# Early prefetch of the first node chunks into the idle accumulator memory, with the row pass, its load and store schedule, and one GpSimd gate adjusted

A Trainium2 kernel in raw Bass, reviewed for correctness before it was run.

## The reference

~~~python
import numpy as np
import jax
import jax.numpy as jnp
def _softmax(x, axis=-1):
    return jax.nn.softmax(x, axis=axis)
def _gelu(x):
    return jax.nn.gelu(x, approximate=True)
def _silu(x):
    return jax.nn.silu(x)
def _sigmoid(x):
    return jax.nn.sigmoid(x)
def _layernorm(x, axis=-1, eps=1e-05):
    m = jnp.mean(x, axis=axis, keepdims=True)
    v = jnp.var(x, axis=axis, keepdims=True)
    return (x - m) / jnp.sqrt(v + eps)
def _scatter_add(tgt, idx, src, axis=0):
    return tgt.at[idx].add(src)
def _segment_sum(src, seg, n):
    return jax.ops.segment_sum(src, seg, n)
kernel_name = 'mk_gnn_ffn_d1_gnn_r8_cf3b71'
def setup_inputs(seed: int=0):
    np.random.seed(seed)
    _w = jnp.asarray
    def _rec_inputs():
        import jax
        import jax.numpy as jnp
        _gk = jax.random.key(seed)
        x = -0.0002117 + 1 * jax.random.normal(jax.random.fold_in(_gk, 1), (12500, 256), jnp.float32)
        _s = jax.random.randint(jax.random.fold_in(_gk, 2), (100000,), 0, 12500, jnp.int32)
        _d = jax.random.randint(jax.random.fold_in(_gk, 3), (100000,), 0, 12500, jnp.int32)
        _loop = jnp.arange(12500, dtype=jnp.int32)
        src = jnp.concatenate([_s, _d, _loop])
        dst = jnp.concatenate([_d, _s, _loop])
        _o = jnp.argsort(dst, stable=True)
        src = src[_o]
        dst = dst[_o]
        return (x, src, dst)
    x, src, dst = _rec_inputs()
    def _L0_gnn_setup():
        import jax, jax.numpy as jnp
        import numpy as np
        N_NODES = 12500
        N_EDGES = 200000
        IN_CH = 256
        OUT_CH = 256
        BN_EPS = 1e-05
        def gcn_conv(x, W, b, src, dst, n_nodes):
            loop = jnp.arange(n_nodes)
            s = jnp.concatenate([src, loop])
            d = jnp.concatenate([dst, loop])
            ones = jnp.ones(s.shape[0], dtype=x.dtype)
            deg = jax.ops.segment_sum(ones, d, num_segments=n_nodes)
            dinv = jnp.where(deg > 0, jax.lax.rsqrt(deg), 0.0)
            norm = dinv[s] * dinv[d]
            xw = x @ W
            msg = xw[s] * norm[:, None]
            out = jax.ops.segment_sum(msg, d, num_segments=n_nodes)
            return out + b
        def batch_norm(x, gamma, beta):
            mean = jnp.mean(x, axis=0)
            var = jnp.mean(jnp.square(x - mean), axis=0)
            return (x - mean) * jax.lax.rsqrt(var + BN_EPS) * gamma + beta
        key = jax.random.key(seed)
        ks = jax.random.split(key, 8)
        x = jax.random.normal(ks[0], (N_NODES, IN_CH), dtype=jnp.float32)
        edge_index = jax.random.randint(ks[1], (2, N_EDGES), 0, N_NODES, dtype=jnp.int32)
        s1 = 1.0 / np.sqrt(IN_CH)
        s2 = 1.0 / np.sqrt(OUT_CH)
        W1 = jax.random.uniform(ks[2], (IN_CH, OUT_CH), jnp.float32, -s1, s1)
        b1 = jnp.zeros((OUT_CH,), jnp.float32)
        W2 = jax.random.uniform(ks[3], (OUT_CH, OUT_CH), jnp.float32, -s2, s2)
        b2 = jnp.zeros((OUT_CH,), jnp.float32)
        gamma1 = jnp.ones((OUT_CH,), jnp.float32)
        beta1 = jnp.zeros((OUT_CH,), jnp.float32)
        gamma2 = jnp.ones((OUT_CH,), jnp.float32)
        beta2 = jnp.zeros((OUT_CH,), jnp.float32)
        return {'x': x, 'edge_index': edge_index, 'W1': W1, 'b1': b1, 'W2': W2, 'b2': b2, 'gamma1': gamma1, 'beta1': beta1, 'gamma2': gamma2, 'beta2': beta2}
    _L0_gnn_all = _L0_gnn_setup()
    _L0_gnn_in = {k: v for k, v in _L0_gnn_all.items() if k in ('W1', 'b1', 'W2', 'b2', 'gamma1', 'beta1', 'gamma2', 'beta2')}
    del _L0_gnn_all
    def _L0_ffn_setup():
        import jax, jax.numpy as jnp
        import numpy as np
        E, D, H, TOP_K = (6, 256, 256, 2)
        ROUTER_H = D // 2
        key = jax.random.key(seed)
        ks = jax.random.split(key, 12)
        s = 1.0 / np.sqrt(D)
        sh = 1.0 / np.sqrt(H)
        sr = 1.0 / np.sqrt(ROUTER_H)
        return {'features': jax.random.normal(ks[0], (8, 512, D), dtype=jnp.float32), 'router_w1': jax.random.uniform(ks[1], (D, ROUTER_H), jnp.float32, -s, s), 'router_b1': jnp.zeros((ROUTER_H,), jnp.float32), 'router_w2': jax.random.uniform(ks[2], (ROUTER_H, E), jnp.float32, -sr, sr), 'router_b2': jnp.zeros((E,), jnp.float32), 'expert_w1': jax.random.uniform(ks[3], (E, D, H), jnp.float32, -s, s), 'expert_b1': jnp.zeros((E, H), jnp.float32), 'expert_w2': jax.random.uniform(ks[4], (E, H, H), jnp.float32, -sh, sh), 'expert_b2': jnp.zeros((E, H), jnp.float32), 'expert_w3': jax.random.uniform(ks[5], (E, H, D), jnp.float32, -sh, sh), 'expert_b3': jnp.zeros((E, D), jnp.float32)}
    _L0_ffn_all = _L0_ffn_setup()
    _L0_ffn_in = {k: v for k, v in _L0_ffn_all.items() if k in ('router_w1', 'router_b1', 'router_w2', 'router_b2', 'expert_w1', 'expert_b1', 'expert_w2', 'expert_b2', 'expert_w3', 'expert_b3')}
    del _L0_ffn_all
    return {'x': x, 'src': src, 'dst': dst, 'L0_gnn_W1': _L0_gnn_in['W1'], 'L0_gnn_b1': _L0_gnn_in['b1'], 'L0_gnn_W2': _L0_gnn_in['W2'], 'L0_gnn_b2': _L0_gnn_in['b2'], 'L0_gnn_gamma1': _L0_gnn_in['gamma1'], 'L0_gnn_beta1': _L0_gnn_in['beta1'], 'L0_gnn_gamma2': _L0_gnn_in['gamma2'], 'L0_gnn_beta2': _L0_gnn_in['beta2'], 'L0_ffn_router_w1': _L0_ffn_in['router_w1'], 'L0_ffn_router_b1': _L0_ffn_in['router_b1'], 'L0_ffn_router_w2': _L0_ffn_in['router_w2'], 'L0_ffn_router_b2': _L0_ffn_in['router_b2'], 'L0_ffn_expert_w1': _L0_ffn_in['expert_w1'], 'L0_ffn_expert_b1': _L0_ffn_in['expert_b1'], 'L0_ffn_expert_w2': _L0_ffn_in['expert_w2'], 'L0_ffn_expert_b2': _L0_ffn_in['expert_b2'], 'L0_ffn_expert_w3': _L0_ffn_in['expert_w3'], 'L0_ffn_expert_b3': _L0_ffn_in['expert_b3']}
def reference(x, src, dst, L0_gnn_W1, L0_gnn_b1, L0_gnn_W2, L0_gnn_b2, L0_gnn_gamma1, L0_gnn_beta1, L0_gnn_gamma2, L0_gnn_beta2, L0_ffn_router_w1, L0_ffn_router_b1, L0_ffn_router_w2, L0_ffn_router_b2, L0_ffn_expert_w1, L0_ffn_expert_b1, L0_ffn_expert_w2, L0_ffn_expert_b2, L0_ffn_expert_w3, L0_ffn_expert_b3):
    import jax
    import jax.numpy as jnp
    def _L0_gnn_ref(x, edge_index, W1, b1, W2, b2, gamma1, beta1, gamma2, beta2):
        import jax, jax.numpy as jnp
        import numpy as np
        N_NODES = 12500
        N_EDGES = 200000
        IN_CH = 256
        OUT_CH = 256
        BN_EPS = 1e-05
        def gcn_conv(x, W, b, src, dst, n_nodes):
            loop = jnp.arange(n_nodes)
            s = jnp.concatenate([src, loop])
            d = jnp.concatenate([dst, loop])
            ones = jnp.ones(s.shape[0], dtype=x.dtype)
            deg = jax.ops.segment_sum(ones, d, num_segments=n_nodes)
            dinv = jnp.where(deg > 0, jax.lax.rsqrt(deg), 0.0)
            norm = dinv[s] * dinv[d]
            xw = x @ W
            msg = xw[s] * norm[:, None]
            out = jax.ops.segment_sum(msg, d, num_segments=n_nodes)
            return out + b
        def batch_norm(x, gamma, beta):
            mean = jnp.mean(x, axis=0)
            var = jnp.mean(jnp.square(x - mean), axis=0)
            return (x - mean) * jax.lax.rsqrt(var + BN_EPS) * gamma + beta
        src, dst = (edge_index[0], edge_index[1])
        identity = x
        out = gcn_conv(x, W1, b1, src, dst, N_NODES)
        out = jax.nn.relu(batch_norm(out, gamma1, beta1))
        out = gcn_conv(out, W2, b2, src, dst, N_NODES)
        out = batch_norm(out, gamma2, beta2)
        out = jax.nn.relu(out + identity)
        return out
    def _L0_ffn_ref(features, router_w1, router_b1, router_w2, router_b2, expert_w1, expert_b1, expert_w2, expert_b2, expert_w3, expert_b3):
        import jax, jax.numpy as jnp
        import numpy as np
        E, D, H, TOP_K = (6, 256, 256, 2)
        ROUTER_H = D // 2
        rh = jax.nn.relu(features @ router_w1 + router_b1)
        expert_logits = jax.nn.softmax(rh @ router_w2 + router_b2, axis=-1)
        top_w, top_i = jax.lax.top_k(expert_logits, TOP_K)
        routing_weights = jax.nn.softmax(top_w, axis=-1)
        h1 = jax.nn.relu(jnp.einsum('bsd,edh->bseh', features, expert_w1) + expert_b1)
        h2 = jax.nn.relu(jnp.einsum('bseh,ehf->bsef', h1, expert_w2) + expert_b2)
        expert_out = jnp.einsum('bsef,efo->bseo', h2, expert_w3) + expert_b3
        sel = jnp.take_along_axis(expert_out, top_i[:, :, :, None], axis=2)
        combined = jnp.sum(sel * routing_weights[..., None], axis=2)
        return combined
    edge_index = jnp.stack([src, dst])
    x = x + _L0_gnn_ref(_layernorm(x, axis=-1), edge_index, L0_gnn_W1, L0_gnn_b1, L0_gnn_W2, L0_gnn_b2, L0_gnn_gamma1, L0_gnn_beta1, L0_gnn_gamma2, L0_gnn_beta2)
    x = x + _L0_ffn_ref(_layernorm(x, axis=-1)[None], L0_ffn_router_w1, L0_ffn_router_b1, L0_ffn_router_w2, L0_ffn_router_b2, L0_ffn_expert_w1, L0_ffn_expert_b1, L0_ffn_expert_w2, L0_ffn_expert_b2, L0_ffn_expert_w3, L0_ffn_expert_b3)[0]
    return x
_drawn_inputs = setup_inputs
def setup_inputs(seed=0):
    import zlib
    import numpy as np
    out = dict(_drawn_inputs(seed))
    spreads = {'L0_gnn_b1': (0.0, 0.8),
     'L0_gnn_b2': (0.0, 0.8),
     'L0_gnn_gamma1': (1.0, 0.2),
     'L0_gnn_beta1': (0.0, 0.1),
     'L0_gnn_gamma2': (1.0, 0.2),
     'L0_gnn_beta2': (0.0, 0.1),
     'L0_ffn_router_b1': (0.0, 0.363),
     'L0_ffn_router_b2': (0.0, 0.1),
     'L0_ffn_expert_b1': (0.0, 0.8),
     'L0_ffn_expert_b2': (0.0, 0.497),
     'L0_ffn_expert_b3': (0.0, 0.1)}
    factors = {}
    for name, (base, spread) in spreads.items():
        noise = np.random.default_rng([zlib.crc32(name.encode()), seed]).standard_normal(out[name].shape)
        drawn = base * np.exp(spread * noise) if base else spread * noise
        out[name] = jnp.asarray(drawn.astype(out[name].dtype))
    for name, factor in factors.items():
        out[name] = (out[name] * factor).astype(out[name].dtype)
    return out
~~~

## The kernel before

This version passed the check below.

Parts that the change does not touch are left out, as marked.

~~~python
from contextlib import ExitStack
import numpy as np
import concourse.bass as bass
from concourse import mybir
F32 = mybir.dt.float32
BF16 = mybir.dt.bfloat16
I32 = mybir.dt.int32
U32 = mybir.dt.uint32
ALU = mybir.AluOpType
ACT = mybir.ActivationFunctionType
AX = mybir.AxisListType
RMAX = bass.bass_isa.ReduceOp.max
RADD = bass.bass_isa.ReduceOp.add
P = 128
RB = 112
BPC = 4
CH = RB * BPC
EC = P
CPG = 8
GE = EC * CPG
WIN = 128
GWIN = 256
DCH = 16
TB = 2
TOK = P * TB
RING = 4
SLOTS = RING * CPG
STAGE = 16
QUAD = 4
STAGE_BUFS = 4
BIG = float(1 << 20)
EPS = 1e-5
def sizes(n_nodes, n_edges):
# ... lines 34 to 39 left out
    return n_chunks, n_groups, n_tables, stride
def wait(eng, sem, value):
    if not isinstance(value, int) or value > 0:
        eng.wait_ge(sem, value)
def hold(eng):
    eng.nop(nofuse=True)
class Chain:
    def __init__(self, eng, sem):
        self.eng, self.sem, self.base, self.n = eng, sem, 0, 0
    def begin(self, base):
        self.base, self.n = base, 0
    def step(self, instruction):
        self.n += 1
        instruction.then_inc(self.sem, 1)
        self.eng.wait_ge(self.sem, self.base + self.n)
def gnn_moe(nc, N, E, x, src, dst, W1, b1, W2, b2, gamma1, beta1, gamma2, beta2,
            rw1, rb1, rw2, rb2, ew1, eb1, ew2, eb2, ew3, eb3, out):
    D = x.shape[1]
    KH = D // P
    NX = ew1.shape[0]
    NCH, NG, NT, STRIDE = sizes(N, E)
    STRIDES = NG // STRIDE
    NPAD = NCH * CH
    NBLK = NCH * BPC
    NW = -(-NPAD // GWIN)
    WIDTH = max(NPAD, NW * GWIN)
    WMAX = NPAD - WIN
    TG = min(NT * P, NG + 16)
    TAIL = N - (NCH - 1) * CH
    PAIRS = NCH // 2
    LOW = P // 4
    NHI = NPAD // LOW
    HALF = NHI // 2
    DSTEPS = NG * CPG // DCH
    DBUF, DBASE = 4, 2
    HWIN = 12
    NBASE = DSTEPS // DBASE
    LEAD = 2
    TABLE_BANKS = NT * GE // 512
    BASE_GROUPS = NG // NBASE
    LATE = 4 * min(2, NCH // 12, WIDTH // (4 * BPC * (D + 9)))
    EARLY = NCH - LATE
    ROW = D + 4 + NX + 1
    ROW += ROW % 2
    XR = NPAD + TOK
    SLOPE, MARGIN = 0.98 * N * GE / E, CH // 8
    def line(n):
        return min(float(WMAX), SLOPE * n - MARGIN)
    CATCH = min(g for g in range(STRIDES) if line(g * STRIDE + LEAD) >= (g + 1) * CH)
    NEAR_END = min(n for n in range(NG + 1) if n == NG or line(n) >= (STRIDES + 1) * CH)
    DUOS = [(a, b) for a in range(NX) for b in range(a + 1, NX)]
    NDUO = len(DUOS)
    ON_ACT = (NDUO + 1) // 2
    TILES = (NPAD + NDUO * (TOK - 1)) // TOK
    assert 3 < CATCH < STRIDES - 1 and NCH == STRIDES + 2 and NEAR_END <= NG - LEAD
    assert all(line(g * STRIDE + LEAD) >= (g + (g >= CATCH)) * CH for g in range(STRIDES))
    assert D == 256 and 3 <= STRIDES <= NCH + 1 and PAIRS >= 4 and NPAD % P == 0 and NHI % 4 == 0 and HALF <= GWIN and DSTEPS % DBUF == 0 and 0 < LATE and NCH % 4 == 0 and WIDTH >= LATE * BPC * (D + 9) + 3 * BPC * D and LATE < EARLY // 2 and HALF >= 2 * HWIN and NHI // 4 <= P and NHI + HWIN <= 512 and DSTEPS >= 4 and NBLK <= P and 2 * TABLE_BANKS <= 8 and NG % RING == 0 and (NG * CPG) % (STAGE * STAGE_BUFS) == 0 and 0 < TAIL <= CH and rw1.shape[1] == P and TILES <= P and NX <= 8 and KH * TOK <= 512 and TB * D <= 512
    t_dram = [nc.dram_tensor(f"messages_{n}", (NPAD, D), F32, kind="Internal").ap() for n in (1, 2)]
    routed = nc.dram_tensor("routed_rows", (NDUO * XR + TOK, ROW), F32, kind="Internal").ap()
    w_dram = nc.dram_tensor("window_starts", (NT * P,), I32, kind="Internal").ap()
    dinv_dram = nc.dram_tensor("dinv_row", (NPAD,), F32, kind="Internal").ap()
    with ExitStack() as ctx:
        def sb(name, shape, dt=F32):
            return ctx.enter_context(nc.sbuf_tensor(name, shape, dt))
        def sem(name):
            return ctx.enter_context(nc.semaphore(name))
        def sems(name, n):
            return [sem(f"{name}{i}") for i in range(n)]
        acc = sb("acc", [P, KH, WIDTH])
        spare = sb("spare", [P, WIDTH])
        tables = sb("tables", [P, 2 * max(TG * CPG, KH * 2 * CH)])
        relT = tables[:, 0:TG * CPG]
        srcT = tables[:, TG * CPG:2 * TG * CPG]
        ring = sb("ring", [P, 2 * BPC * ROW + KH * CH])
        z_mem = sb("z_mem", [P, KH * CH])
        rows_mem = sb("rows_mem", [P, 4 * BPC * D])
# ... lines 116 to 122 left out
        relk = sb("relk", [P, CPG])
        wrow = sb("wrow", [1, NT * P], I32)
        bnst = sb("bnst", [P, KH, NCH, 6])
        ln_part = sb("ln_part", [RB, 3, BPC])
# ... lines 127 to 130 left out
        dn = sb("dn", [NBLK, RB])
        wlo = sb("wlo", [P, NT])
        whi = sb("whi", [P, NT])
        w_int = sb("w_int", [P, NT], I32)
        flags = sb("flags", [P, 4])
        bad_int = sb("bad_int", [P, 1], I32)
# ... lines 137 to 140 left out
        ps = ctx.enter_context(nc.psum_tensor("ps", [P, 8, 512], F32))
        accflat = acc[:, :, :].rearrange("p k n -> p (k n)")
        TE = NT * GE
# ... lines 144 to 146 left out
        src_f = accflat[:, 3 * TE:4 * TE].rearrange("p (t e) -> p t e", t=NT)
        tmp_f = accflat[:, 4 * TE:5 * TE].rearrange("p (t e) -> p t e", t=NT)
        iota_i = accflat[:, 5 * TE:5 * TE + GWIN].bitcast(I32)
        lent = [5 * TE + GWIN]
        def lend(n_bytes):
            a = accflat[:, lent[0]:lent[0] + n_bytes // 4]
            lent[0] += n_bytes // 4
            assert lent[0] <= KH * WIDTH
            return a
        group_i, group_f, group_lo = lend(4 * NT).bitcast(I32), lend(4 * NT), lend(4 * NT)
        dstT_i, digit_i = lend(4 * TG * CPG).bitcast(I32), lend(4 * TG * CPG).bitcast(I32)
        loT, hiT = lend(2 * TG * CPG).bitcast(BF16), lend(2 * TG * CPG).bitcast(BF16)
        hrT, hfT = lend(2 * TG * CPG).bitcast(BF16), lend(4 * TG * CPG)
        highT = [hiT, hrT]
        w_all, base_i, base_f = lend(4 * NT * P).bitcast(I32), lend(4 * NBASE).bitcast(I32), lend(4 * NBASE)
        zeros_bf = lend(2 * P).bitcast(BF16)
        deg_check, deg_bad = lend(16), lend(4).bitcast(I32)
# ... lines 164 to 168 left out
        src3 = srcT.bitcast(I32).rearrange("p (g j) -> p g j", j=CPG)
        srcidx = srcT.bitcast(I32)
        dg = ring[0:NHI // 4, 0:P]
        counted_in = ring[0:LOW, P:P + NHI]
        slots = spare[:, 0:SLOTS * D].rearrange("p (s f) -> p s f", s=SLOTS)
        onehot_mem = spare[:, SLOTS * D:SLOTS * D + CPG * GWIN]
        onehot = onehot_mem.rearrange("p (u j w) -> p u j w", u=2, j=CPG)
        onehot_gen = onehot_mem.rearrange("p (j w) -> p j w", j=CPG)
        dinv_all = spare[:, 0:NPAD]
        dinv_at = SLOTS * D + CPG * GWIN
        dinv_now, dinv_last = spare[:, dinv_at:dinv_at + CH], [spare[:, dinv_at + n * CH:dinv_at + (n + 1) * CH] for n in (1, 2)]
        lin_tmps = [rbuf[:, u, :, :].rearrange("p b f -> p (b f)")[:, 0:KH * CH].rearrange("p (k n) -> p k n", k=KH) for u in range(2)]
        y_row = [mem[0:RB, n * BPC * D:(n + 1) * BPC * D].rearrange("p (b f) -> p b f", b=BPC)
                 for mem in (ring, rows_mem) for n in range(2)]
        v_row = [buf[0:RB, u, :, :] for buf in (xbuf, rbuf) for u in range(2)]
        LATE_BLOCKS = LATE * BPC
        x_late = spare[0:RB, 0:LATE_BLOCKS * D].rearrange("p (b f) -> p b f", f=D)
        st_late = spare[0:RB, LATE_BLOCKS * D:LATE_BLOCKS * (D + 6)].rearrange("p (b s) -> p b s", s=6)
        sum_late, dif_late, m2_late = [spare[0:RB, LATE_BLOCKS * (D + n):LATE_BLOCKS * (D + n + 1)] for n in (6, 7, 8)]
        v_early = [mem[0:RB, at:at + BPC * D].rearrange("p (b f) -> p b f", b=BPC)
                   for mem, at in [(spare, LATE_BLOCKS * (D + 9) + n * BPC * D) for n in range(3)] + [(ring, 0)]]
        def v_rows_of(t, q):
            return v_early[q] if not isinstance(t, int) or t < EARLY else x_late[:, (t - EARLY) * BPC:(t - EARLY + 1) * BPC, :]
        def in_rows(eng, body):
            for t in range(4):
                body(t, t)
            with eng.Fori(1, EARLY // 4) as i:
                for q in range(4):
                    body(i * 4 + q, q)
            for t in range(EARLY, NCH):
                body(t, t % 4)
        class Region:
            def __init__(self, mem, start=0):
                self.mem, self.at = mem, start
            def take(self, parts, *shape):
                n = int(np.prod(shape))
                a = self.mem[0:parts, self.at:self.at + n]
                self.at += n
                assert self.at <= self.mem.shape[1]
                if len(shape) == 1:
                    return a
                names = "abcd"[:len(shape)]
                return a.rearrange(f"p ({' '.join(names)}) -> p {' '.join(names)}", **dict(zip(names, shape)))
        ln_bias = ln_tmp[:, 1, :]
        B2 = 2 * BPC
        EA, EB = 2 * KH * D + 2 * KH + 1, KH * D + D
        old_dinv = Region(spare)
        x_in = [[xbuf[0:RB, 0, :, :], xbuf[0:RB, 1, :, :]], [old_dinv.take(RB, BPC, D) for _ in range(2)]]
# ... lines 217 to 237 left out
        XBUFS = len(xrow)
        X_ID, X_BEST, X_SHIFT, X_RSTD = [slice(D + n, D + n + 1) for n in range(4)]
        X_LOGITS, X_NEXT, X_EXPS = slice(D + 4, D + 4 + NX), slice(D + 4 + NX, D + 5 + NX), slice(D + 4, D + 5 + NX)
# ... lines 241 to 247 left out
        WX_CHUNKS = min(NCH, -(-NX * (EA + EB) // CH))
# ... lines 249 to 265 left out
        RANKS = 128
# ... lines 267 to 316 left out
        NCONST = 2 + 6
        NROUTER, NEXPERT = 4, 4 * NX + 2 * KH
        GATHERS = NG * CPG
        DINV_FREE = dinv_at // CH
        DINV_PARTS = [(0, 4), (4, DINV_FREE), (DINV_FREE, NCH)]
        DINV_WAITS = [0, 4, 4]
        PER_ROUND = RING * CPG // STAGE
        STAGES = PER_ROUND * (NG // RING) + 3
        L1, L2 = 0, 1
        def nodes(ap, t):
            return ap[bass.ds(t * CH, CH), :].rearrange("(b p) f -> p b f", p=RB)
        def in_pairs(eng, body, last=PAIRS):
            for u in range(2):
                body(u, u)
# ... lines 331 to 334 left out
        def turned_rows(q):
            return ps[0:RB, 2 * q:2 * q + 2, :].rearrange("p a (b f) -> p (a b) f", b=2)
        def in_fours(eng, body, first=0, last=NCH):
            for t in range(first, 4):
                body(t, t % 4)
# ... lines 340 to 343 left out
            for t in range(max(NCH - 4, 4), last):
                body(t, t % 4)
        def strides(eng, fours, finish, begin=None):
            per = STRIDE // RING
            assert per == 2
# ... lines 349 to 387 left out
        fill_flat = fill.rearrange("p b f -> p (b f)")
        def fill_region(eng, e):
            tail = eng.value_load(tail_int[0:1, e:e + 1], min_val=e * XR, max_val=e * XR + NPAD)
            eng.dma_start(routed[bass.ds(tail, TOK), :].rearrange(whole, b=TB), fill_flat).then_inc(filled, 16)
        def routing(eng, body):
            for i in range(-1, PAIRS):
                body(i, i % XBUFS, i + 1 < PAIRS, i + 2 < PAIRS)
        def tiles(eng, body):
            for u in range(2):
                body(u, u, TILES > u + 1, TILES > u + 2)
            last = (TILES - 2) // 2
            if last > 1:
                with eng.Fori(1, last) as i:
                    for u in range(2):
                        body(i * 2 + u, u, True, True)
            for s in range(2 * last, TILES):
                body(s, s % 2, TILES > s + 1, TILES > s + 2)
        def each_tile(eng, body):
            in_pairs(eng, body, TILES // 2)
            if TILES % 2:
                body(TILES - 1, 0)
        block = ctx.enter_context(nc.Block())
        @block.sync
        def _(sp):
            sp.dma_start(dst_i, dst.rearrange("(t q e) -> q t e", q=P, e=GE)).then_inc(edges_in, 16)
            sp.dma_start(src_i, src.rearrange("(t q e) -> q t e", q=P, e=GE)).then_inc(edges_in, 16)
            for n, w in enumerate((W1, W2)):
                sp.dma_start(wconv[:, n, :, :], w.rearrange("(k p) n -> p k n", p=P)).then_inc(consts_in, 16)
            with nc.allow_non_contiguous_dma(reason="small vectors, one feature a partition"):
                for n, v in enumerate((b1, gamma1, beta1, b2, gamma2, beta2)):
                    sp.dma_start(vec[:, n, :], v.rearrange("(k p) -> p k", p=P)).then_inc(consts_in, 16)
            sp.wait_ge(w_ready, 1)
            with nc.allow_non_contiguous_dma(reason="one window start a partition"):
                sp.dma_start(w_dram.rearrange("(t q) -> q t", q=P), w_int[:, :]).then_inc(w_row, 16)
            sp.wait_ge(w_row, 16)
            sp.dma_start(wrow[:, :], w_dram.rearrange("(o n) -> o n", o=1)).then_inc(w_row, 16)
            sp.dma_start(w_all, w_dram.rearrange("(o n) -> o n", o=1).to_broadcast([P, NT * P])).then_inc(w_row, 16)
            def stat_load(t, u):
                wait(sp, stats_done, t - 1)
                sp.dma_start(xbuf[0:RB, u, :, :], nodes(x, t)).then_inc(stat_x_in[u], 16)
            def late_load(n):
                sp.dma_start(x_late[:, bass.ds(n * BPC, BPC), :], nodes(x, EARLY + n)).then_inc(late_in, 16)
            for u in range(2):
                stat_load(u, u)
            with sp.Fori(1, LATE + 1) as i:
                for u in range(2):
                    stat_load(i * 2 + u, u)
                late_load(i - 1)
            if LATE + 1 < EARLY // 2:
                with sp.Fori(LATE + 1, EARLY // 2) as i:
                    for u in range(2):
                        stat_load(i * 2 + u, u)
            sp.wait_ge(dinv_ready, 1)
            sp.dma_start(dinv_dram.rearrange("(h l) -> h l", l=P), dg[:, :]).then_inc(dn_in, 16)
            sp.wait_ge(dn_in, 16)
            sp.dma_start(dn[:, :], dinv_dram.rearrange("(n p) -> n p", p=RB)).then_inc(dn_in, 16)
            sp.wait_ge(stats_done, EARLY)
            def v_load(t, q):
                wait(sp, v_ready, t - 3)
                sp.dma_start(v_row[q], nodes(x, t)).then_inc(x_in_sem[q], 16)
            def v_store(t, q):
                sp.wait_ge(v_ready, t + 1)
                sp.dma_start(nodes(t_dram[0], t), v_rows_of(t, q)).then_inc(stored[q], 16)
            for q in range(4):
                v_load(q, q)
            with sp.Fori(1, EARLY // 4) as i:
                for q in range(4):
                    v_store(i * 4 + q - 4, q)
                    v_load(i * 4 + q, q)
            for t in range(EARLY - 4, NCH):
                v_store(t, t % 4)
            for q in range(4):
                sp.wait_ge(stored[q], 16 * (NCH // 4))
            dinv_row = dinv_dram.rearrange("(o n) -> o n", o=1)
            def dinv_load(run):
                def load(out, t, done):
                    sp.dma_start(out, dinv_row[:, bass.ds(t * CH, CH)].to_broadcast([P, CH])).then_inc(done, 16)
                for n in range(2):
                    load(dinv_last[n], STRIDES + n, dinv_last_in)
                load(dinv_now, 0, dinv_in)
                with sp.Fori(1, STRIDES) as t:
                    sp.wait_ge(lin_scaled[run], t)
                    load(dinv_now, t, dinv_in)
            sp.wait_ge(v_turned, NCH)
            dinv_load(L1)
            sp.wait_ge(agg_done, 1)
            for n, (t0, t1) in enumerate(DINV_PARTS):
                if t1 == NCH:
                    sp.wait_ge(lin_scaled[L1], NCH)
                sp.dma_start(dinv_all[:, t0 * CH:t1 * CH], dinv_row[:, t0 * CH:t1 * CH].to_broadcast([P, (t1 - t0) * CH])).then_inc(dinv_part[n], 16)
            def y_store(t, q):
                sp.wait_ge(y_copied[q % 2], half(t, q % 2) + 1)
                sp.dma_start(nodes(t_dram[1], t), y_row[q]).then_inc(stored[q], 16)
            in_fours(sp, y_store)
            dinv_load(L2)
            sp.wait_ge(lin_scaled[1], NCH)
            with nc.allow_non_contiguous_dma(reason="small vectors, one feature a partition"):
                sp.dma_start(rw1_sb, rw1.rearrange("(k p) n -> p k n", p=P)).then_inc(router_in, 16)
# ... lines 486 to 488 left out
            def x_load(t, q):
                wait(sp, x1_done, t - 3)
                sp.dma_start(x_in[q // 2][q % 2], nodes(x, t)).then_inc(x_in_sem[q], 16)
            for q in range(4):
                x_load(q, q)
            with sp.Fori(1, NCH // 4) as i:
                for q in range(4):
                    x_load(i * 4 + q, q)
# ... lines 497 to 514 left out
            def tile_load(s, u):
                wait(sp, y_biased, 3 * s - 5 if not isinstance(s, int) or s >= 2 else 0)
                hold(sp)
                at = sp.value_load(tile_int[0:1, 2, bass.ds(s, 1)], min_val=0, max_val=NDUO * XR)
# ... lines 519 to 525 left out
        def _(pool):
            pool.memset(ident[:, :], 0.0).then_inc(ident_ready, 1)
            pool.iota(iota_i, pattern=[[1, GWIN]], base=0, channel_multiplier=0).then_inc(iota_ready, 1)
            pool.iota(group_i, pattern=[[P, NT]], base=0, channel_multiplier=1).then_inc(group_ready, 1)
            pool.wait_ge(ident_ready, 1)
            pool.affine_select(out=ident[:, :], in_=ident[:, :], compare_op=ALU.not_equal, fill=1.0, base=0,
# ... lines 532 to 537 left out
            def gathers(layer):
                pool.wait_ge(v_turned, NCH)
                for q in range(4):
                    pool.wait_ge(stored[q], 16 * (NCH // 4) * (layer + 1))
                def gather(i, n):
                    block = i * STAGE_BUFS + n
                    pool.wait_ge(stage_ready, block + 1 + layer * STAGES)
                    for s in range(STAGE):
                        c = n * STAGE + s
                        if c % CPG == 0:
                            g = i * (STAGE_BUFS * STAGE // CPG) + c // CPG
                            wait(pool, groups_used, g - RING + 1 + layer * NG)
                            hold(pool)
                        pool.indirect_dma_start(
                            out=slots[:, c % SLOTS, :], out_offset=None, in_=t_dram[layer],
                            in_offset=bass.IndirectOffsetOnAxis(ap=idx_stage[:, n, s:s + 1], axis=0),
                        ).then_inc(got[c % SLOTS // QUAD], 16)
                for n in range(STAGE_BUFS):
                    gather(0, n)
                with pool.Fori(1, GATHERS // (STAGE_BUFS * STAGE)) as i:
                    for n in range(STAGE_BUFS):
                        gather(i, n)
            gathers(L1)
            gathers(L2)
            pool.wait_ge(agg_done, 2)
            pool.iota(iota_pb, pattern=[[RB, B2]], base=0, channel_multiplier=1).then_inc(masks_made, 1)
            pool.memset(tri_f, 1.0).then_inc(masks_made, 1)
            pool.memset(up_to, 1.0).then_inc(masks_made, 1)
            pool.wait_ge(masks_made, 3)
            pool.affine_select(out=tri_f, in_=tri_f, compare_op=ALU.is_gt, fill=0.0, base=0, pattern=[[1, RB]],
                               channel_multiplier=-1).then_inc(masks_made, 1)
            pool.affine_select(out=up_to, in_=up_to, compare_op=ALU.is_ge, fill=0.0, base=0, pattern=[[1, NDUO], [-1, NDUO]],
                               channel_multiplier=0).then_inc(masks_made, 1)
            for e in range(NX):
                pool.memset(mark[:, e:e + 1], -float(1 << (NX - 1 - e)))
            for n, (a, b) in enumerate(DUOS):
                pool.memset(duo_mark[:, n:n + 1], -float((1 << (NX - 1 - a)) + (1 << (NX - 1 - b))))
            for n, duo_next in enumerate(DUOS[1:] + DUOS[-1:]):
                pool.memset(steps_of[:, 0, n:n + 1], float(duo_next[0] - DUOS[n][0]))
                pool.memset(steps_of[:, 1, n:n + 1], float(duo_next[1] - DUOS[n][1]))
            for n, (base, limit) in enumerate(((0.0, BIG), (1.0, BIG), (0.0, float(NDUO * XR)))):
                pool.memset(tile_base[:, n:n + 1], base)
                last = pool.memset(tile_limit[:, n:n + 1], limit)
            last.then_inc(masks_made, 1)
            def route(i, q):
                pool.wait_ge(rows_ready, i + 1)
                hold(pool)
                for b in range(B2):
                    pool.indirect_dma_start(
                        out=routed, out_offset=bass.IndirectOffsetOnAxis(ap=addr_int[:, q, b:b + 1], axis=0),
                        in_=xrow[q][:, b, :], in_offset=None).then_inc(routed_out[q], 16)
            with pool.Fori(0, PAIRS // XBUFS) as j:
                for q in range(XBUFS):
                    route(j * XBUFS + q, q)
            for i in range(PAIRS - PAIRS % XBUFS, PAIRS):
                route(i, i % XBUFS)
            def put_rows(s, u):
                pool.wait_ge(y_weighted, s + 1)
                wait(pool, added[1 - u], 16 * TB * (half(s - 1, 1 - u) + 1) if not isinstance(s, int) or s > 0 else 0)
                hold(pool)
                for b in range(TB):
# ... lines 599 to 605 left out
        def _(act):
            act.wait_ge(dst_turned, 1)
            for n in range(NT):
                ng = min(P, TG - n * P)
                turned = turned_table(NT + n)
                last = act.activation(src3[:, n * P:n * P + ng, :], turned[:, 0:ng, :], ACT.Copy)
            last.then_inc(src_kept, 1)
            unused = rbuf[0:RB, 0, :, :]
            row_steps = Chain(act, row_chain)
# ... lines 615 to 637 left out
            def v_keep(t, q):
                act.wait_ge(v_turned, t + 1)
                hold(act)
                act.activation(acc[:, :, bass.ds(t * CH, CH)], ps[:, 2 * q:2 * q + KH, 0:CH], ACT.Copy).then_inc(v_kept, 1)
            in_fours(act, v_keep)
            def aggregate(layer):
# ... lines 644 to 652 left out
                def keep_window(g, u):
                    act.wait_ge(groups_used, g + 1 + layer * NG)
                    wait(act, win_turned, g - 1 + layer * NG if not isinstance(g, int) or g > 1 else 0)
                    hold(act)
                    act.activation(win_rows[:, u, :], ps[0:WIN, u, 0:D], ACT.Copy).then_inc(win_kept, 1)
# ... lines 658 to 662 left out
                def add_bias(t):
                    act.wait_ge(lin_scaled[layer], t + 1)
                    hold(act)
                    for k in range(KH):
# ... lines 667 to 686 left out
                act.activation(bn_sc[:, 0, :], bn_sc[:, 1, :], ACT.Sqrt).then_inc(bn_sd, 1)
            act.wait_ge(src_kept, 1)
            act.wait_ge(consts_in, 16 * NCONST)
            act.wait_ge(flag_ready, 1)
# ... lines 691 to 698 left out
            def copy_y(t, q):
                act.wait_ge(y_turned, t + 1)
                act.wait_ge(stored[q], 16 * (NCH // 4 + t // 4))
                hold(act)
                act.activation(y_row[q], turned_rows(q), ACT.Copy).then_inc(y_copied[1], 1)
# ... lines 704 to 715 left out
            def norm_x(t, u, par):
                act.wait_ge(x_in_sem[par * 2 + u], 16 * (EARLY // 4 + t // 4 + 1))
                wait(act, x1_done, t - 1)
                hold(act)
# ... lines 720 to 851 left out
        def _(dve):
# ... lines 853 to 899 left out
            dve.wait_ge(tables_turned, 1)
            keep_table(rel3).then_inc(tables_ready, 1)
            dve.wait_ge(w_row, 48)
            first_w = w_all[:, 0:NG].rearrange("p (b g) -> p b g", g=BASE_GROUPS)[:, :, 0]
# ... lines 904 to 948 left out
            dve.tensor_copy(counted_in, deg_sums[:, 0:NHI]).then_inc(deg_kept, 1)
            dve.wait_ge(late_in, 16 * LATE)
            for b in range(LATE_BLOCKS // 2):
                dve.bn_stats(st_late[:, b, :], x_late[:, b, :])
# ... lines 953 to 960 left out
            dve.reciprocal(dg, dg).then_inc(dinv_ready, 1)
            dve.wait_ge(stats_done, EARLY)
            early = ln_tmp[:, 0, 0:NBLK - LATE_BLOCKS]
            dve.tensor_scalar(early, early, EPS, None, ALU.add).then_inc(root_wanted, 1)
# ... lines 965 to 969 left out
            def aggregate(run):
# ... lines 971 to 979 left out
                def fast(g, u):
# ... lines 981 to 984 left out
                    dve.wait_ge(win_turned, g + 1 + run * NG)
                    wait(dve, ev_fast, g + run * NG if not isinstance(g, int) or g > 0 else 0)
                    dve.tensor_tensor(sums(w, WIN), sums(w, WIN), ps[:, 2 + u, 0:KH * WIN].rearrange("p (k w) -> p k w", k=KH),
                                      ALU.add).then_inc(ev_fast, 1)
# ... lines 989 to 1008 left out
                def scale(t, bank=4, freed=None):
# ... lines 1010 to 1016 left out
                    dve.wait_ge(lin_done[run], t + 1)
                    wait(dve, lin_biased[run], t if freed is None else freed)
                    hold(dve)
                    dve.tensor_tensor(tmp_of(t), ps[:, bank:bank + KH, 0:CH], part, ALU.mult).then_inc(lin_scaled[run], 1)
                def stats(t, width=CH):
                    dve.wait_ge(lin_biased[run], t + 1)
# ... lines 1023 to 1030 left out
                def stride_end(t):
                    scale(t)
                    if not isinstance(t, int) or t > 0:
                        stats(t - 1)
                with dve.If(bad == 0):
# ... lines 1036 to 1038 left out
                    dve.wait_ge(ev_fast, NG * (run + 1))
                    dve.memset(marker[:, run, 3:4], 0.0).then_inc(agg_done, 1)
                    for t in range(STRIDES, NCH):
                        scale(t, last_banks(t), t - 1)
                        stats(t - 1)
                with dve.Else():
                    dve.memset(marker[:, run, 0:1], 0.0).then_inc(mm_gen[run], 1)
                    dve.memset(marker[:, run, 1:2], 0.0).then_inc(ev_gen[run], 1)
                    dve.memset(marker[:, run, 4:5], 0.0).then_inc(rk_gen[run], 1)
                    with dve.Fori(0, NG) as g:
                        general(g)
                    dve.wait_ge(ev_gen[run], NG * NW + 1)
                    dve.memset(marker[:, run, 3:4], 0.0).then_inc(agg_done, 1)
                    scale(0)
                    with dve.Fori(1, STRIDES) as t:
                        stats(t - 1)
                        scale(t)
                    for t in range(STRIDES, NCH):
                        stats(t - 1)
                        scale(t)
                step(stats(NCH - 1, TAIL))
                for k in range(KH):
                    last = dve.bn_aggr(bn_mv[:, k, :], bnst[:, k, :, :].rearrange("p t s -> p (t s)"))
                step(last)
                dve.tensor_scalar(bn_sc[:, 1, :], bn_mv[:, :, 1], EPS, None, ALU.add).then_inc(bn_var, 1)
                dve.wait_ge(bn_sd, run + 1)
                step(dve.reciprocal(bn_sc[:, 1, :], bn_sc[:, 0, :]))
                step(dve.tensor_tensor(bn_sc[:, 2, :], vec[:, 3 * run + 1, :], bn_sc[:, 1, :], ALU.mult))
                step(dve.tensor_tensor(bn_sc[:, 3, :], bn_mv[:, :, 0], bn_sc[:, 2, :], ALU.mult))
                dve.tensor_tensor(bn_sc[:, 3, :], vec[:, 3 * run + 2, :], bn_sc[:, 3, :], ALU.subtract).then_inc(bn_ready, 1)
            dve.wait_ge(dn_turned, 1)
            step(dve.tensor_copy(dcol[:, :], ps[0:RB, 7, 0:NBLK]))
            step(dve.tensor_tensor(dcol[:, :], dcol[:, :], ln_rstd[:, :], ALU.mult))
            def v_rows(t, q):
                rows = v_rows_of(t, q)
                if not isinstance(t, int) or t < EARLY:
                    dve.wait_ge(x_in_sem[q], 16 * (t // 4 + 1))
                    wait(dve, stored[q], 16 * (t // 4))
                    wait(dve, v_turned, t - 3)
                    hold(dve)
                    x_rows = v_row[q]
                else:
                    x_rows = rows
                for b in range(BPC):
                    at = t * BPC + b
                    last = dve.tensor_scalar(rows[:, b, :], x_rows[:, b, :], ln_mean[:, bass.ds(at, 1)],
                                             dcol[:, bass.ds(at, 1)], ALU.subtract, ALU.mult)
                last.then_inc(v_ready, 1)
            in_rows(dve, v_rows)
            dve.wait_ge(consts_in, 16 * NCONST)
            dve.wait_ge(v_kept, NCH)
            for q in range(4):
                dve.wait_ge(stored[q], 16 * (NCH // 4))
            aggregate(L1)
            def scale_y(t):
                dve.wait_ge(relu_done, t + 1)
                hold(dve)
# ... lines 1096 to 1098 left out
            def scale_and_copy(t, q):
                for n in (1, 2):
                    if isinstance(t, int) and t + 1 == DINV_WAITS[n]:
                        dve.wait_ge(dinv_part[n], 16)
                if not isinstance(t, int) or t + 1 < NCH:
                    scale_y(t + 1)
                if q % 2 == 0:
                    dve.wait_ge(y_turned, t + 1)
                    dve.wait_ge(stored[q], 16 * (NCH // 4 + t // 4))
                    hold(dve)
                    dve.tensor_copy(y_row[q], turned_rows(q)).then_inc(y_copied[0], 1)
# ... lines 1110 to 1114 left out
            dve.wait_ge(y_turned, NCH)
            aggregate(L2)
            step(dve.memset(run_bf, 0.0))
            dve.memset(ones_bf, 1.0).then_inc(ones_made, 1)
# ... lines 1119 to 1127 left out
            VAR_STEPS, ROUTE_STEPS, PLACE_STEPS = 4, 13, 2
# ... lines 1129 to 1290 left out
            TILE_STEPS = 4
# ... lines 1292 to 1362 left out
        def _(pe):
# ... lines 1364 to 1373 left out
            turn_table(dst_f, 0)
            turn_table(src_f, NT).then_inc(dst_turned, 1)
            pe.wait_ge(rel_ready, 1)
            pe.wait_ge(dst_kept, 1)
            turn_table(dst_f, 0).then_inc(tables_turned, 1)
            pe.wait_ge(src_kept, 1)
            pe.wait_ge(ident_ready, 3)
            pe.wait_ge(base_ready, 1)
# ... lines 1382 to 1421 left out
            pe.wait_ge(flag_ready, 1)
            pe.wait_ge(tables_ready, 1)
            bad = pe.value_load(bad_int[0:1, 0:1], min_val=0, max_val=1)
            def aggregate(run):
# ... lines 1426 to 1433 left out
                def turn_window(g, u):
                    pe.wait_ge(win_kept, g + 1 + run * NG)
                    wait(pe, ev_fast, g - 1 + run * NG if not isinstance(g, int) or g > 1 else 0)
                    hold(pe)
                    for k in range(KH):
# ... lines 1439 to 1467 left out
                def lin_begin(t):
                    wait(pe, lin_scaled[run], t)
                    for m in range(KH - 1):
                        lin_part(t, m)
# ... lines 1472 to 1482 left out
                with pe.If(bad == 0):
# ... lines 1484 to 1487 left out
                    lin_part(STRIDES, 1, last_banks(STRIDES)).then_inc(lin_done[run], 1)
                    pe.wait_ge(lin_scaled[run], STRIDES)
                    pe.wait_ge(ev_fast, NG * (run + 1))
                    lin_part(STRIDES + 1, 0, last_banks(STRIDES + 1))
                    lin_part(STRIDES + 1, 1, last_banks(STRIDES + 1)).then_inc(lin_done[run], 1)
                with pe.Else():
                    with pe.Fori(0, NG // RING) as i:
                        for q in range(RING):
                            general(i, q)
                    pe.wait_ge(agg_done, run + 1)
                    lin(0)
                    with pe.Fori(1, NCH) as t:
# ... lines 1500 to 1502 left out
            def v_turn(t, q):
                pe.wait_ge(v_ready, t + 1)
                wait(pe, v_kept, t - 3)
                for b in range(BPC):
                    for k in range(KH):
                        last = turn(ps[:, 2 * q + k, b * RB:(b + 1) * RB], v_rows_of(t, q)[:, b, k * P:(k + 1) * P])
                last.then_inc(v_turned, 1)
            in_rows(pe, v_turn)
            pe.wait_ge(consts_in, 16 * NCONST)
# ... lines 1512 to 1607 left out
            def hidden(layer, s, u, x):
                if layer == 0:
                    pe.wait_ge(xT_done, s + 1)
                    pe.wait_ge(expert_a, 2 * s + x + 1)
                    for f in (h2_act, h2_dve):
                        wait(pe, f, 2 * s + x - 1 if not isinstance(s, int) or s > 0 else 0)
                    rhs, done = xT, l1_done
                else:
# ... lines 1616 to 1649 left out
_INS = ["x", "src", "dst", "L0_gnn_W1", "L0_gnn_b1", "L0_gnn_W2", "L0_gnn_b2", "L0_gnn_gamma1", "L0_gnn_beta1",
        "L0_gnn_gamma2", "L0_gnn_beta2", "L0_ffn_router_w1", "L0_ffn_router_b1", "L0_ffn_router_w2", "L0_ffn_router_b2",
        "L0_ffn_expert_w1", "L0_ffn_expert_b1", "L0_ffn_expert_w2", "L0_ffn_expert_b2", "L0_ffn_expert_w3", "L0_ffn_expert_b3"]
def kernel(**inputs):
# ... lines 1654 to 1662 left out
    for name in _INS:
# ... lines 1664 to 1670 left out
        args.append(nc.dram_tensor(f"in_{name}_dram", a.shape, _mybir.dt.from_np(a.dtype), kind="ExternalInput").ap())
    shape = (n_chunks * CH + P, inputs["x"].shape[1])
    args.append(nc.dram_tensor("out_0_dram", shape, _mybir.dt.float32, kind="ExternalOutput").ap())
# ... lines 1674 to 1677 left out
~~~

## The change

While the degree count runs, the lower part of `acc` holds edge-list staging that is no longer needed once the transposed tables exist. The change loads the first `HELD` = 8 chunks of `x` there, so that the scaling pass after the degrees starts from SBUF and the four `v_row` buffers already prefetch chunks 8 to 11. The row loops are peeled to match. GpSimd builds its routing masks only after the second layer's last linear chunk has been scaled.

~~~diff
--- before.py
+++ after.py
@@ -78,8 +78,9 @@
     TABLE_BANKS = NT * GE // 512
     BASE_GROUPS = NG // NBASE
     LATE = 4 * min(2, NCH // 12, WIDTH // (4 * BPC * (D + 9)))
     EARLY = NCH - LATE
+    HELD = LATE
     ROW = D + 4 + NX + 1
     ROW += ROW % 2
     XR = NPAD + TOK
     SLOPE, MARGIN = 0.98 * N * GE / E, CH // 8
@@ -90,8 +91,9 @@
     DUOS = [(a, b) for a in range(NX) for b in range(a + 1, NX)]
     NDUO = len(DUOS)
     ON_ACT = (NDUO + 1) // 2
     TILES = (NPAD + NDUO * (TOK - 1)) // TOK
+    assert HELD % 4 == 0 and 4 <= HELD <= EARLY - 8 and HELD * BPC * D <= 5 * NT * GE and BPC * D >= CH
     assert 3 < CATCH < STRIDES - 1 and NCH == STRIDES + 2 and NEAR_END <= NG - LEAD
     assert all(line(g * STRIDE + LEAD) >= (g + (g >= CATCH)) * CH for g in range(STRIDES))
     assert D == 256 and 3 <= STRIDES <= NCH + 1 and PAIRS >= 4 and NPAD % P == 0 and NHI % 4 == 0 and HALF <= GWIN and DSTEPS % DBUF == 0 and 0 < LATE and NCH % 4 == 0 and WIDTH >= LATE * BPC * (D + 9) + 3 * BPC * D and LATE < EARLY // 2 and HALF >= 2 * HWIN and NHI // 4 <= P and NHI + HWIN <= 512 and DSTEPS >= 4 and NBLK <= P and 2 * TABLE_BANKS <= 8 and NG % RING == 0 and (NG * CPG) % (STAGE * STAGE_BUFS) == 0 and 0 < TAIL <= CH and rw1.shape[1] == P and TILES <= P and NX <= 8 and KH * TOK <= 512 and TB * D <= 512
     t_dram = [nc.dram_tensor(f"messages_{n}", (NPAD, D), F32, kind="Internal").ap() for n in (1, 2)]
@@ -186,14 +188,15 @@
         st_late = spare[0:RB, LATE_BLOCKS * D:LATE_BLOCKS * (D + 6)].rearrange("p (b s) -> p b s", s=6)
         sum_late, dif_late, m2_late = [spare[0:RB, LATE_BLOCKS * (D + n):LATE_BLOCKS * (D + n + 1)] for n in (6, 7, 8)]
         v_early = [mem[0:RB, at:at + BPC * D].rearrange("p (b f) -> p b f", b=BPC)
                    for mem, at in [(spare, LATE_BLOCKS * (D + 9) + n * BPC * D) for n in range(3)] + [(ring, 0)]]
+        x_held = accflat[0:RB, 0:HELD * BPC * D].rearrange("p (t f) -> p t f", t=HELD)
         def v_rows_of(t, q):
             return v_early[q] if not isinstance(t, int) or t < EARLY else x_late[:, (t - EARLY) * BPC:(t - EARLY + 1) * BPC, :]
         def in_rows(eng, body):
-            for t in range(4):
-                body(t, t)
-            with eng.Fori(1, EARLY // 4) as i:
+            for t in range(HELD):
+                body(t, t % 4)
+            with eng.Fori(HELD // 4, EARLY // 4) as i:
                 for q in range(4):
                     body(i * 4 + q, q)
             for t in range(EARLY, NCH):
                 body(t, t % 4)
@@ -426,14 +429,20 @@
                 wait(sp, stats_done, t - 1)
                 sp.dma_start(xbuf[0:RB, u, :, :], nodes(x, t)).then_inc(stat_x_in[u], 16)
             def late_load(n):
                 sp.dma_start(x_late[:, bass.ds(n * BPC, BPC), :], nodes(x, EARLY + n)).then_inc(late_in, 16)
+            def held_load(t, q):
+                sp.dma_start(x_held[:, t, :].rearrange("p (b f) -> p b f", b=BPC), nodes(x, t)).then_inc(x_in_sem[q], 16)
             for u in range(2):
                 stat_load(u, u)
             with sp.Fori(1, LATE + 1) as i:
                 for u in range(2):
                     stat_load(i * 2 + u, u)
                 late_load(i - 1)
+            sp.wait_ge(tables_ready, 1)
+            sp.wait_ge(src_kept, 1)
+            for t in range(HELD):
+                held_load(t, t % 4)
             if LATE + 1 < EARLY // 2:
                 with sp.Fori(LATE + 1, EARLY // 2) as i:
                     for u in range(2):
                         stat_load(i * 2 + u, u)
@@ -442,16 +451,19 @@
             sp.wait_ge(dn_in, 16)
             sp.dma_start(dn[:, :], dinv_dram.rearrange("(n p) -> n p", p=RB)).then_inc(dn_in, 16)
             sp.wait_ge(stats_done, EARLY)
             def v_load(t, q):
-                wait(sp, v_ready, t - 3)
+                wait(sp, v_ready, t - 3 if not isinstance(t, int) else 0)
                 sp.dma_start(v_row[q], nodes(x, t)).then_inc(x_in_sem[q], 16)
             def v_store(t, q):
                 sp.wait_ge(v_ready, t + 1)
                 sp.dma_start(nodes(t_dram[0], t), v_rows_of(t, q)).then_inc(stored[q], 16)
             for q in range(4):
-                v_load(q, q)
-            with sp.Fori(1, EARLY // 4) as i:
+                sp.wait_ge(x_in_sem[q], 16 * HELD // 4)
+                v_load(HELD + q, q)
+            for t in range(HELD):
+                v_store(t, t % 4)
+            with sp.Fori(HELD // 4 + 1, EARLY // 4) as i:
                 for q in range(4):
                     v_store(i * 4 + q - 4, q)
                     v_load(i * 4 + q, q)
             for t in range(EARLY - 4, NCH):
@@ -558,9 +570,9 @@
                     for n in range(STAGE_BUFS):
                         gather(i, n)
             gathers(L1)
             gathers(L2)
-            pool.wait_ge(agg_done, 2)
+            pool.wait_ge(lin_scaled[L2], NCH)
             pool.iota(iota_pb, pattern=[[RB, B2]], base=0, channel_multiplier=1).then_inc(masks_made, 1)
             pool.memset(tri_f, 1.0).then_inc(masks_made, 1)
             pool.memset(up_to, 1.0).then_inc(masks_made, 1)
             pool.wait_ge(masks_made, 3)
@@ -1070,9 +1082,15 @@
             step(dve.tensor_copy(dcol[:, :], ps[0:RB, 7, 0:NBLK]))
             step(dve.tensor_tensor(dcol[:, :], dcol[:, :], ln_rstd[:, :], ALU.mult))
             def v_rows(t, q):
                 rows = v_rows_of(t, q)
-                if not isinstance(t, int) or t < EARLY:
+                if isinstance(t, int) and t < HELD:
+                    dve.wait_ge(x_in_sem[q], 16 * HELD // 4)
+                    wait(dve, stored[q], 16 * (t // 4))
+                    wait(dve, v_turned, t - 3)
+                    hold(dve)
+                    x_rows = x_held[:, t, :].rearrange("p (b f) -> p b f", b=BPC)
+                elif not isinstance(t, int) or t < EARLY:
                     dve.wait_ge(x_in_sem[q], 16 * (t // 4 + 1))
                     wait(dve, stored[q], 16 * (t // 4))
                     wait(dve, v_turned, t - 3)
                     hold(dve)
~~~

## The check

The check is the build for the chip, then a run in the instruction-level simulator with its race detector on. The run must end, and the outputs must be finite and agree with the reference within bounds. The ways it can end:

A. it passes
B. a data race: two accesses to the same memory (SBUF, PSUM or DRAM) that nothing orders, a PSUM bank conflict among them
C. a semaphore race: a wait that different increments can meet, or an increment or clear that is not ordered with a wait and can change what the wait sees
D. deadlock or hang: instructions wait on each other for ever, whether the build finds the cycle, the simulator stops, or the run times out
E. NaN or inf turns up in an output or on the way
F. wrong values: finite, but they differ from the reference by more than the check allows
G. a read of memory that was never written or still holds another tile's data, or an access out of bounds
H. the build refuses the kernel: no space, an operand or instruction that the hardware rules do not allow, or a check of the builder such as low-precision accumulation
I. the chip stops the program with an error

## The review, before the run

Sizes: `CH` = 448, `NCH` = 28, `NG` = 208, `NT` = 2, `EARLY` = 20, `LATE` = `HELD` = 8. The new assert holds: 8 <= 12, 8192 <= 10240, 1024 >= 448.

**x_held over the edge staging.** `x_held` is flat `acc` 0:8192, which is 0:4*TE with TE = 2048. It ends with `src_f` and stops short of `tmp_f`, `iota_i` and everything from `lend`. Below `src_f` the space should be `dst_i`, `src_i` and `dst_f`.
- SP waits for `tables_ready` and `src_kept`. `tables_ready` follows PE's second `turn_table(dst_f, 0)` through `tables_turned`. `src_kept` follows `turn_table(src_f, NT)` through `dst_turned`.
- The integer inputs must already have been consumed to produce those tables.
- The visible degree code uses `dstT_i`, `digit_i`, `loT`, `hiT` and `w_all`, all of them lent above 5*TE.
- The remaining risk is a left-out line that uses flat `acc` 0:8192 as scratch after `tables_ready`. This place deserves the least trust.

**x_held against v_keep.** ACT writes `acc[:, :, bass.ds(t * CH, CH)]` while later held chunks are still unread. For k = 0 it ends at 448(t+1), and held chunk t+1 starts at 1024(t+1), so it can touch only held chunks up to t. DVE has read those before `v_ready` reaches t+1; PE waits for that, and ACT waits for `v_turned`. The k = 1 half starts at 12544, beyond the held area. Safe.

**x_in_sem counts.** Each q receives two held loads, giving 32. SP waits `16 * HELD // 4` = 32 before `v_load(HELD + q, q)`, so the third DMA cannot help meet DVE's wait for 32. The two held DMAs share a semaphore, but no one waits for an intermediate value. Chunks 8 to 11 bring the count to 48, and DVE's dynamic wait at t = 8 is 16*(2+1) = 48. SP's loop i = 3, 4 adds two more, for five per q. The later `EARLY // 4 + t // 4 + 1` wait keeps its base.

**Loads and stores.** Stores cover 0–7 in the peel, 8–15 in the loop and 16–27 in the tail, so each q stores seven times, matching `16 * (NCH // 4)`. Loads cover 8–11, 12–15 and 16–19. `v_load(12)` waits for `v_ready` 9, after chunk 8 has been read from the same `v_row`. The unguarded loads of 8–11 are the first uses of `v_row` after `sp.wait_ge(stats_done, EARLY)`, where chunks 0–3 stood before.

**v_early reuse.** The held branch keeps `wait(dve, stored[q], 16 * (t // 4))` and `wait(dve, v_turned, t - 3)`, so chunks 4–7 cannot overwrite rows still being stored or turned. DVE and PE share `in_rows`, so peel and loop agree. PE's `v_kept` wait is unchanged and still guards the PSUM banks.

**Deadlock.** SP now stops in mid-statistics, with chunks 18 and 19 unloaded. `tables_ready` needs edge loads, window work and PE turns, and `src_kept` needs `dst_turned`. SP's `w_row` transfers are issued earlier, and nothing visible on that path needs the last statistics chunks. DVE's `late_in` needs only loads already issued. No cycle found.

**GpSimd gate.** `lin_scaled[L2]` reaches exactly `NCH` in either branch. DVE signals it after `agg_done`, so the new wait is stricter. Scaling the last chunk needs gathers already issued and no mask. It cannot form a cycle.

**Shapes and numerics.** A held row reshapes to [112, 4, 256], the same shape as `v_row` and `nodes(x, t)`. All of it is loaded before it is read, and the arithmetic is unchanged.

Chances: A 0.80, B 0.09, C 0.02, D 0.03, E 0.01, F 0.02, G 0.01, H 0.02, I 0.00.
Forecast: A.

## The result

The version passed the check. It also gave the right result on a Trainium2 chip.

## An earlier try

An earlier version of this change deadlocked:

~~~text
DeadlockException: Deadlock detected!
simulate(): machine quiescent with 5 timeline(s) still parked — deadlock:
  core 0 I-11701: parked on SemWait { wait: SyncWait { sync_type: semaphore, id: 172, ant_name: Some("v_ready"), wait_mode: sem_ge_imm, wait_value: Some(5), wait_reg: None }, receive_overhead_ns: 12 }
  core 0 I-145: parked on SemWait { wait: SyncWait { sync_type: semaphore, id: 172, ant_name: Some("v_ready"), wait_mode: sem_ge_imm, wait_value: Some(5), wait_reg: None }, receive_overhead_ns: 0 }
  core 0 I-2155: parked on SemWait { wait: SyncWait { sync_type: semaphore, id: 173, ant_name: Some("v_turned"), wait_mode: sem_ge_reg, wait_value: None, wait_reg: Some("Activation_tmp_2152") }, receive_overhead_ns: 4 }
  core 0 I-5639: parked on SemWait { wait: SyncWait { sync_type: semaphore, id: 177, ant_name: Some("stored0"), wait_mode: sem_ge_imm, wait_value: Some(16), wait_reg: None }, receive_overhead_ns: 11 }
  core 0 I-730: parked on SemWait { wait: SyncWait { sync_type: semaphore, id: 173, ant_name: Some("v_turned"), wait_mode: sem_ge_imm, wait_value: Some(28), wait_reg: None }, receive_overhead_ns: 8 }
  Core 0: DVE waits for SP, SP waits for DVE.
[cut]
~~~

From that version to this one:

~~~diff
--- before.py
+++ after.py
@@ -446,19 +446,19 @@
                 with sp.Fori(LATE + 1, EARLY // 2) as i:
                     for u in range(2):
                         stat_load(i * 2 + u, u)
             sp.wait_ge(dinv_ready, 1)
             sp.dma_start(dinv_dram.rearrange("(h l) -> h l", l=P), dg[:, :]).then_inc(dn_in, 16)
             sp.wait_ge(dn_in, 16)
             sp.dma_start(dn[:, :], dinv_dram.rearrange("(n p) -> n p", p=RB)).then_inc(dn_in, 16)
             sp.wait_ge(stats_done, EARLY)
             def v_load(t, q):
-                wait(sp, v_ready, t - 3)
+                wait(sp, v_ready, t - 3 if not isinstance(t, int) else 0)
                 sp.dma_start(v_row[q], nodes(x, t)).then_inc(x_in_sem[q], 16)
             def v_store(t, q):
                 sp.wait_ge(v_ready, t + 1)
                 sp.dma_start(nodes(t_dram[0], t), v_rows_of(t, q)).then_inc(stored[q], 16)
             for q in range(4):
                 sp.wait_ge(x_in_sem[q], 16 * HELD // 4)
                 v_load(HELD + q, q)
             for t in range(HELD):
                 v_store(t, t % 4)
~~~

## Which parts matter

Each of these was run through the same check:

- the change without its part at lines 446 to 453 (from `wait(sp, v_ready, t - 3)`) of the kernel before: failed with a data race ("RaceCondition: Single-core race (core 0) / WRITE(rows_mem) without proper synchronization with prior op WRITE(rows_mem) that updates x_in0 to 48, but this WRITE only waited on x_in0 >= 32. Both are SDMA packets (numbered per (queue, engine) ring, over the whole run, in the order their producers registered them): prior is packets on HWDGE queue of SP (qSPDynamicHW) engines 0,1,2,3,4,5,6,7,8,9,10,11,12,13,14,15 (#51 on engine 0); current is packets on HWDGE queue of SP (qSPDynamicHW) engines 0,1,2,3,4,5,6,7,8,9,10,11,12,13,14,15 (#56 on engine 0): same rin")
- the change without its part at lines 562 to 1074 (from `pool.wait_ge(agg_done, 2)`) of the kernel before: failed with a data race ("RaceCondition: Single-core race (core 0) / READ(rows_mem) without proper synchronization with prior op WRITE(rows_mem) that updates x_in0 to 48, but this READ only waited on x_in0 >= 32. The prior op is SDMA packets on HWDGE queue of SP (qSPDynamicHW) engines 0,1,2,3,4,5,6,7,8,9,10,11,12,13,14,15 (#51 on engine 0). / Prior Instruction I-144 :  SP DMACopy wait:S[x_in0]>=32 out=[dt.float32@rows_mem_set:[[4096, 112], [256, 4], [1, 256]]] in=[dt.float32@in_x_dram_set+917504:[[256, 112], [28672, 4], [1, 256]]] queue=qSPDynamicHW mode=Copy oob_is_err=True cce_")

## Why

Three schedules must agree for the first chunks: SP's loads and stores, DVE's rows, and PE's turns. With `HELD` = 8 and `EARLY` = 20 they do.

**Load against store on SP.** In code order SP issues `v_load(HELD + q, q)` for chunks 8 to 11, and only then `v_store` of chunks 0 to 7. DVE's chunk 4 waits for `stored[0]` at 16, which the store of chunk 0 gives.

- In the earlier try the load of chunk 8 first waited for `v_ready` at 8 − 3 = 5. DVE could bring it only to 4, because its fifth increment lay behind `wait(dve, stored[q], 16 * (t // 4))`. The store that would release DVE stood later in SP's code.
- The trace shows a wait for `stored0` at 16 and the verdict "DVE waits for SP, SP waits for DVE." A second wait for `v_ready` at 5 fits PE's `v_turn(4)`.
- The line `wait(sp, v_ready, t - 3 if not isinstance(t, int) else 0)` drops the wait for the four static loads. No other line changed between that try and this version.

**Why dropping it is safe.** Chunks 0 to 7 no longer pass through `v_row`, so chunks 8 to 11 are its first use in this pass. They follow `sp.wait_ge(stats_done, EARLY)`, as chunks 0 to 3 did before. From chunk 12 on the wait is back: the load of 12 needs `v_ready` 9, given after DVE has read chunk 8 from the same buffer.

**x_in_sem counts.** Each of the four semaphores gets two held loads, which make 32, then 48, 64 and 80.

- SP waits for 32 before the third load, so that load cannot help to meet DVE's wait for the held data. In one report the load carries `S[x_in0]>=32` and source offset 917504, which is 8 × 448 × 256, so it loads chunk 8.
- DVE's chunk 8 then waits for 16 × 3 = 48. The later `EARLY // 4 + t // 4 + 1` wait keeps its base of five loads.

**The two sides must change together.** With the changes to SP's load and store schedule left out, the old loads fill `v_row`, while DVE's held chunks wait only for 32 and never read that buffer. The next load of the buffer is then not ordered after the one that takes `x_in0` to 48: a race of write against write.

With the DVE branch left out, DVE reads `v_row` for the held chunks. The report's read waited only for 32, while the load that takes the count to 48 writes the same memory. The old branch itself waits for 16 at chunk 0 and for 32 at chunk 4; the cut report names no trip.

**x_held under v_keep.** ACT's write for chunk t ends at 448(t+1), below the start of held chunk t+1 at 1024(t+1). It follows `v_turned` t+1, hence DVE's reads of chunks 0 to t. The assert `BPC * D >= CH` records this.

**Not settled.** No run removes `sp.wait_ge(tables_ready, 1)` or `sp.wait_ge(src_kept, 1)` (not run). Without them held loads could overwrite edge staging that is still being read. The GpSimd gate was removed only together with the DVE branch, so the runs do not tell whether `lin_scaled[L2]` is needed in place of `agg_done`. That no left-out line conflicts with the held data in the staging area is shown only by the pass.

## On a chip

The result states that a Trainium2 run gave the right values, so little is left open for these inputs. The two held loads with the same `q` share one semaphore, which the Trainium skill's DMA page calls unsafe when an intermediate count is taken as completion; here, by the code, the first wait is for the full 32. Nothing shown covers other sizes, or the `Else` path unless these inputs take it.

## The review in hindsight

The forecast was right. The deciding step was the count per semaphore: two held loads give 32, SP waits for 32 before the third, and DVE's first dynamic wait is 48. The runs with a part left out fail at exactly these numbers, 32 against 48.

The step "first uses of `v_row`" also holds, and it is why the wait could be dropped.

One real gap: the deadlock paragraph traces only SP's stop in the middle of the statistics. It does not close the cycle nearest to the change, which is loads of chunks 8 to 11 standing before the stores of 0 to 7 while DVE's chunk 4 waits for `stored`. The review noted that these loads are unguarded but treated this only as a question of memory safety. The same fact removes the deadlock that the earlier try hit, and placing 8 − 3 = 5 against DVE's limit of 4 would have shown it.

It was fair in naming left-out uses of the staging area as the least certain place; no run isolates that.

## What to carry to other kernels

When a prefetch moves loads ahead of stores on one engine, write out that engine's order and check that each wait in front of a load can be met without a later store. In the earlier try a wait for 5 could never be met, because the fifth increment needed a store behind it.

When part of the trips get their data from a new buffer, change the loader and the reader together and recount the shared semaphore. Here a data race came both without SP's new load and store schedule and without the DVE branch (left out together with the GpSimd gate).

Where a reader waits for an intermediate total of a shared semaphore, check that no later DMA on it can help to meet that total; here SP waits for 32 before it issues the third load.
